# A change to a kernel

A Trainium2 kernel in raw Bass. Each change is traced through the code before it is run; then its result is given, and at the end why.

## The inputs

From the reference program:

~~~python
kernel_name = 'mk_xattn_ffn_d2_seqx_r4_3f2755'
~~~

The reference program's inputs, by name, type and shape:

~~~text
x: float32 [16, 128, 512]
ctx_2048: float32 [16, 128, 512]
L0_xattn_w_in: float32 [384, 128]
L0_xattn_b_in: float32 [384]
L0_xattn_w_out: float32 [128, 128]
L0_xattn_b_out: float32 [128]
L0_xattn_w_ct: float32 [128, 128]
L0_xattn_b_ct: float32 [128]
L0_ffn_weight1: bfloat16 [1408, 512]
L0_ffn_weight2: bfloat16 [1408, 512]
L0_ffn_weight3: bfloat16 [512, 1408]
L1_xattn_wq: float32 [512, 512]
L1_xattn_bq: float32 [512]
L1_xattn_wkv: float32 [1024, 512]
L1_xattn_bkv: float32 [1024]
L1_xattn_wp: float32 [512, 512]
L1_xattn_bp: float32 [512]
L1_ffn_gate_w: float32 [32, 512]
L1_ffn_bias: float32 [32]
L1_ffn_w_gate: float32 [32, 256, 512]
L1_ffn_w_up: float32 [32, 256, 512]
L1_ffn_w_down: float32 [32, 512, 256]
L1_ffn_sg: float32 [256, 512]
L1_ffn_su: float32 [256, 512]
L1_ffn_sd: float32 [512, 256]
~~~

## The kernel

This version passes the check below. Parts that the changes do not touch are left out, as marked.

~~~python
import math
from contextlib import ExitStack
import concourse.bass as bass
from concourse import mybir
ALU = mybir.AluOpType
ACT = mybir.ActivationFunctionType
AX = mybir.AxisListType
F32 = mybir.dt.float32
F16 = mybir.dt.float16
BF16 = mybir.dt.bfloat16
U32 = mybir.dt.uint32
P = 128
NB, S, D = 16, 128, 512
# ... lines 14 to 18 left out
QT = D // P
# ... lines 20 to 49 left out
def phase_layer0_attention(nc, T, I):
# ... lines 51 to 84 left out
    ot = sb("o_t", [P, D], F32)
# ... lines 86 to 171 left out
    MNB = MBLK // P
# ... lines 173 to 176 left out
    with nc.Block() as block:
# ... lines 178 to 400 left out
        def _(pe):
# ... lines 402 to 425 left out
            def scores(u, b, g, c):
# ... lines 427 to 433 left out
                for k in range(2):
                    kt = 2 * kp + k
                    lo, hi, off = chunk_cols(kt)
                    mm = pe.matmul(s[:, k, off:off + hi - lo], kst[0:98, b, h, kt * P:(kt + 1) * P],
                                   qst[0:98, b, h, lo:hi], start=False, stop=(k == 1))
                mm.then_inc(s_s, 1)
            def pv(u, b, g, kp):
# ... lines 441 to 443 left out
                for k in range(2):
                    kt = 2 * kp + k
                    lo, hi, off = chunk_cols(kt)
                    for j in range(4):
                        mm = pe.matmul(O[32 * j:32 * j + 32, lo:hi], va[:, b, kt, 4 * g + j, :],
                                       pt[:, 4 * kp + j, k * WIN + off - kept(kp)[0]:k * WIN + off - kept(kp)[0] + hi - lo],
                                       start=(kt == 0), stop=(kt == QT - 1), skip_group_check=True)
# ... lines 451 to 465 left out
            def ct(i):
# ... lines 467 to 505 left out
            def body(j, i, b, first, last, final):
# ... lines 507 to 550 left out
                for c in range(8):
# ... lines 552 to 594 left out
                    if c == 7 and not first:
                        pe.wait_ge(s_otc, i)
                        ct(i - 1)
# ... lines 598 to 609 left out
            ct(i)
            nf4_sum(NCH - 1, 0, NF_KS)
        @block.vector
        def _(dve):
# ... lines 614 to 653 left out
            def take_max(u, g, c):
# ... lines 655 to 661 left out
                for k in range(2):
                    at = 8 * hp + QT * k + qt
                    op = dve.tensor_tensor_reduce(masked[:, c % 2, k, off:off + hi - lo], M[c % 2][:, k, off:off + hi - lo], mask[:, k, off:off + hi - lo],
                                                  1.0, -3e38, ALU.add, ALU.max, mx[:, g, at:at + 1])
# ... lines 666 to 719 left out
            def block_recip(lo, hi):
                at = slice(lo * MNB, hi * MNB)
                dve.wait_ge(s_am, 1 if lo == 0 else 5)
                chain(dve.tensor_scalar(rsc1[:, at], sc1[:, at], TINY, None, ALU.max))
                chain(dve.reciprocal(rsc1[:, at], rsc1[:, at]))
# ... lines 725 to 852 left out
def attention_weights(nc, ctx):
    sb = lambda n, s, d: ctx.enter_context(nc.sbuf_tensor(n, s, d))
    sem = lambda n: ctx.enter_context(nc.semaphore(n))
# ... lines 856 to 877 left out
def round_attention_weights(dve, W, ident, part):
# ... lines 879 to 882 left out
    elif part == 2:
# ... lines 884 to 887 left out
    elif part < 5:
# ... lines 889 to 893 left out
    elif part < 7:
# ... lines 895 to 897 left out
    elif part == 7:
# ... lines 899 to 903 left out
def phase_layer0_ffn(nc, T, I, W):
    ctx = ExitStack()
    sb = lambda n, s, d: ctx.enter_context(nc.sbuf_tensor(n, s, d))
    sem = lambda n: ctx.enter_context(nc.semaphore(n))
    x, wn, ident, identb, ones = T["x"], T["wn"], T["ident"], T["identb"], T["ones"]
    XS = 2048.0
    GT = 4
# ... lines 911 to 944 left out
    def tile_banks():
        out = []
        for ft in range(0, FT, 2):
            for m in range(2):
                out.append([(m * 5632 + f * D + kt * P, m, f) for f in range(ft, min(ft + 2, FT)) for kt in range(KT)])
        for ft in range(0, FT, 2):
            out.append([(2 * 5632 + kt * FF + f * P, 2, f) for f in range(ft, min(ft + 2, FT)) for kt in range(KT)])
# ... lines 952 to 977 left out
    def copy_rows(copy, bank, gi, t):
        return copy(xt[:, :, :, bass.ds(gi * N + t * P, P)], bank16(bank, F16).rearrange("p (q k c) -> p q k c", q=2, k=KT))
    with nc.Block() as block:
# ... lines 981 to 990 left out
        def _(pe):
            def turn_rows(bank, gi, t):
                pe.wait_ge(s_lo, GT * gi + t + 1)
                for q in range(2):
                    for kt in range(KT):
                        mm = pe.transpose(bank16(bank, F16)[:, (q * KT + kt) * P:(q * KT + kt + 1) * P],
                                          xp[:, t, q, kt * P:(kt + 1) * P], ident16[:])
# ... lines 998 to 1016 left out
            def hidden(n, g, ft, par):
# ... lines 1018 to 1021 left out
                for m, bank in ((0, A[par]), (1, B[par])):
                    for kt in range(KT):
                        for q in range(2):
                            mm = pe.matmul(bank[:], w12[:, m, kt, ft * P:(ft + 1) * P],
                                           xt[:, q, kt, bass.ds(g * N, N)],
                                           start=(kt == 0 and q == 0), stop=(kt == KT - 1 and q == 1))
# ... lines 1028 to 1056 left out
        def _(act):
# ... lines 1058 to 1063 left out
            for p, (what, n, _, _) in enumerate(order):
# ... lines 1065 to 1071 left out
                elif what == "x" and n % 2 == 0:
# ... lines 1073 to 1092 left out
        def _(dve):
# ... lines 1094 to 1096 left out
            def rows(gi, t):
                return x[:, bass.ds(GT * gi + t, 1), :].rearrange("p o d -> p (o d)")
            def row_stats(gi, t):
                ge(dve, s_n, GT * gi)
                dve.bn_stats(stats[:, t, :], rows(gi, t)).then_inc(s_st, 1)
# ... lines 1102 to 1110 left out
            def split_rows(gi, t):
# ... lines 1112 to 1115 left out
                dve.tensor_scalar(xn[:, t % 2, :], rows(gi, t), mv[:, t, 0:1], rstd[:, t, :], ALU.subtract, ALU.mult).then_inc(s_n, 1)
# ... lines 1117 to 1141 left out
            for p, (what, n, _, _) in enumerate(order):
# ... lines 1143 to 1147 left out
                elif what == "x" and n % 2 == 1:
# ... lines 1149 to 1158 left out
            def body(g, last):
                for ft in range(FT):
# ... lines 1161 to 1164 left out
                    else:
                        if ft < GT:
                            row_stats(g + 1, ft)
                        elif ft == GT + 1:
                            invert(g + 1)
                        elif ft > GT + 1 and ft < 2 * GT + 2:
                            split_rows(g + 1, ft - GT - 2)
                if not last:
                    for t in (1, 3):
                        dve.wait_ge(s_xT, GT * (g + 1) + t + 1)
                        copy_rows(dve.tensor_copy, XBANK[t], g + 1, t).then_inc(s_xTd, 1)
                dve.wait_ge(s_o, FT * g + FT + FREE)
                for t in range(GT):
                    dve.scalar_tensor_tensor(out=rows(g, t), in0=O[t][:], scalar=hinv[:, 0:1], in1=rows(g, t),
                                             op0=ALU.mult, op1=ALU.add).then_inc(s_x2, 1)
                for t in range(GT):
                    dve.wait_ge(s_x2, GT * g + GT + t + 1)
                    dve.bn_stats(T["stats"][:, bass.ds(GT * g + t, 1), :].rearrange("p o s -> p (o s)"), rows(g, t)).then_inc(s_st3, 1)
            groups(dve, body)
    ctx.close()
def phase_layer1_attention(nc, T, I, W):
    ctx = ExitStack()
    sb = lambda n, s, d: ctx.enter_context(nc.sbuf_tensor(n, s, d))
    sem = lambda n: ctx.enter_context(nc.semaphore(n))
    x, ident, identb, ones = T["x"], T["ident"], T["identb"], T["ones"]
    H, DH, SCALE = H1, D1, D1 ** -0.5
    GB = 2
    GN = GB * P
    NG = NB // GB
    w_int, w_s, diag, wkv, bqk, bv_row, bp_row = (W[k] for k in ("int", "scale", "diag", "kv", "bqk", "bv", "bp"))
    s_w, s_wr, s_wch = W["s_w"], W["s_wr"], W["s_wch"]
    wq_t = sb("c_wq_t", [P, KT, D], BF16)
    wp_t = sb("c_wp_t", [P, KT, D], BF16)
    wp_row = sb("c_wp_row", [P, D], F32)
    mv = sb("c_mv", [P, NB, 2], F32)
    std = sb("c_std", [P, NB, 1], F32)
    rstd = sb("c_rstd", [P, NB, 1], F32)
    ct = sb("c_ctx_t", [P, 2, KT, GN], F32)
    xn = sb("c_xn", [P, D], F32)
    am = sb("c_am", [P, 2], F32)
    rr = sb("c_rr", [P, 1], F32)
    xq = sb("c_xq", [P, 2, D], BF16)
    sxd = sb("c_sx_diag", [P, 2, P], F32)
    xqt = sb("c_xq_t", [P, KT, GN], BF16)
    sx_row = sb("c_sx_row", [P, GN], F32)
    qs = sb("c_q_scaled", [P, 2, GN], F32)
    qt = sb("c_q_t", [P, 2, KT, GN], F32)
    kbd = sb("c_k_diag", [P, 2, KT, GB, 4, P], F32)
    v = sb("c_v", [P, 2, GB, D], F32)
    nm = sb("c_negmax", [P, 2, 4], F32)
    pr = sb("c_probs", [P, 2, 4, P], F32)
    sm = sb("c_sums", [P, 2, H], F32)
    pt = sb("c_probs_t", [P, 2, 4 * P], F32)
    oc = sb("c_o_t", [P, D], F32)
    rs = sb("c_o_recip", [P, H], F32)
    on = sb("c_o", [P, D], F32)
    oam = sb("c_o_am", [P, 2, 1], F32)
    orr = sb("c_o_rr", [P, 1], F32)
    oq = sb("c_oq", [P, D], BF16)
    oqt = sb("c_oq_t", [P, KT, P], BF16)
    od = sb("c_out", [P, D], F32)
    SB = [ctx.enter_context(nc.psum_tensor(f"c_s{k}", [P, 4, P], F32)) for k in range(2)]
    TB = [ctx.enter_context(nc.psum_tensor(f"c_t{k}", [P, 4 * P], F32)) for k in range(2)]
    OB = ctx.enter_context(nc.psum_tensor("c_ob", [P, D], F32))
    R = [ctx.enter_context(nc.psum_tensor(f"c_r{k}", [P, D], F32)) for k in range(3)]
    s_wT, s_wc, s_wrow = (sem(n) for n in ("c_w_turn", "c_w_copy", "c_w_row"))
    s_ctx = [sem("c_ctx0"), sem("c_ctx1")]
    s_z = sem("c_zero")
    s_st, s_mv, s_std, s_rstd = (sem(n) for n in ("c_bn", "c_mv_done", "c_std_done", "c_rstd_done"))
    s_ch, s_xq = sem("c_quant_step"), sem("c_xq_done")
    s_xqT, s_xqc, s_sx, s_sxc = (sem(n) for n in ("c_xq_turn", "c_xq_copy", "c_sx_row_mm", "c_sx_copy"))
    s_q, s_qs, s_qb, s_k, s_kc, s_v, s_vc = (sem(n) for n in
        ("c_q_mm", "c_q_scale", "c_q_bias", "c_k_mm", "c_k_copy", "c_v_mm", "c_v_copy"))
    s_S, s_nm, s_ex, s_T, s_pc, s_pv = (sem(n) for n in ("c_scores", "c_max", "c_exp", "c_p_turn", "c_p_copy", "c_pv"))
    s_oc, s_on, s_rs, s_om, s_och, s_oq = (sem(n) for n in ("c_o_copy", "c_o_turn", "c_o_rs", "c_o_norm", "c_o_step", "c_oq_done"))
    s_oqT, s_oqc, s_out, s_os, s_x3, s_bp = (sem(n) for n in ("c_oq_turn", "c_oq_copy", "c_out_mm", "c_out_scale", "c_x3", "c_bp_add"))
    def ge(e, s, val):
        if not isinstance(val, int) or val > 0:
            e.wait_ge(s, val)
    def pairs(e, body):
        for k in range(2):
            body(k, k, k == 0, False)
        with nc.Fori(1, NG // 2 - 1, engines=[e.engine], hint_back_edge=True) as t:
            for k in range(2):
                body(2 * t + k, k, False, False)
        for k in range(2):
# ... lines 1251 to 1256 stand in the diff
        return (b[:].rearrange("p a c -> p (a c)") if b in SB else b[:]).bitcast(BF16)
    ctx_t = I["ctx_t"].rearrange("(k p) t -> p k t", p=P)
    with nc.Block() as block:
        @block.sync
        def _(sp):
            def load(g, par):
                ge(sp, s_k, 4 * g - 4)
                ge(sp, s_v, 2 * g - 2)
                sp.dma_start(ct[:, par, :, :], ctx_t[:, :, bass.ds(g * GN, GN)]).then_inc(s_ctx[par], 16)
            load(0, 0)
            def body(g, par, first, last):
                if not last:
                    load(g + 1, 1 - par)
            pairs(sp, body)
        @block.gpsimd
        def _(pool):
            pool.memset(kbd[:], 0.0).then_inc(s_z, 1)
            pool.wait_ge(s_wr, 16 * 5)
            def add_bp(i):
                pool.wait_ge(s_xq, i + 1)
                pool.tensor_tensor(x[:, i, :], x[:, i, :], bp_row[:], ALU.add).then_inc(s_bp, 1)
            with pool.Fori(0, NB) as i:
                add_bp(i)
        @block.tensor
        def _(pe):
            def weight_turn(n):
                m, t = n // KT, n % KT
                if n >= len(WB):
                    pe.wait_ge(s_wc, n - len(WB) + 1)
                for kt in range(KT):
# ... lines 1287 to 1299 stand in the diff
                if half == 0:
                    if bb == 0:
                        ge(pe, s_qs, 2 * g)
                    else:
                        pe.wait_ge(s_kc, 4 * g + 2)
                for kt in (2 * half, 2 * half + 1):
                    mm = pe.matmul(R[1 - bb][:], ct[:, par, kt, bb * P:(bb + 1) * P], wkv[:, kt, D:2 * D],
                                   start=(kt == 0), stop=(kt == KT - 1), skip_group_check=True)
                if half == 1:
                    mm.then_inc(s_v, 1)
            def xq_turn(g, bb):
                if bb == 0:
                    pe.wait_ge(s_vc, 2 * g + 1)
                else:
                    pe.wait_ge(s_xqc, 2 * g + 1)
                pe.wait_ge(s_xq, 2 * g + bb + 1)
                for kt in range(KT):
                    mm = pe.transpose(bank16(R[1])[:, kt * P:(kt + 1) * P], xq[:, bb, kt * P:(kt + 1) * P], identb[:])
                mm.then_inc(s_xqT, 1)
            def sx_rows():
                for bb in range(GB):
                    mm = pe.matmul(R[1][:, GN + bb * P:GN + (bb + 1) * P], ones[:], sxd[:, bb, :], start=True, stop=True)
# ... lines 1322 to 1331 stand in the diff
                        mm = pe.matmul(R[half][:, o * GN:(o + 1) * GN], wq_t[:, kt, ot * P:(ot + 1) * P], xqt[:, kt, :],
                                       start=(kt == 0), stop=(kt == KT - 1))
                mm.then_inc(s_q, 1)
            def piece(g, par, k):
                if k == 0:
                    k_proj(g, par, 0)
                    k_proj(g, par, 1)
                elif k == 1:
                    v_proj(g, par, 0, 0)
                elif k == 2:
                    v_proj(g, par, 0, 1)
                    v_proj(g, par, 1, 0)
                elif k == 3:
                    v_proj(g, par, 1, 1)
                    xq_turn(g, 0)
                elif k == 4:
                    xq_turn(g, 1)
                    sx_rows()
                    k_proj(g, par, 2)
                    k_proj(g, par, 3)
                elif k == 6:
                    q_proj(g, 0)
                elif k == 7:
                    q_proj(g, 1)
            def scores(n, par, bb, ot):
                ge(pe, s_ex, n - 1)
                pe.matmul(SB[ot % 2][:], qt[:, par, ot, bb * P:(bb + 1) * P], kbd[:, par, ot, bb, :, :],
                          start=True, stop=True).then_inc(s_S, 1)
            def turn(n, k):
                pe.wait_ge(s_ex, n + 1)
                ge(pe, s_pc, n - 1)
                for j in range(4):
                    mm = pe.transpose(TB[k % 2][:, j * P:(j + 1) * P], pr[:, k % 2, j, :], ident[:])
                mm.then_inc(s_T, 1)
            def pv(par, bb, ot):
                for j in range(4):
                    mm = pe.matmul(OB[32 * j:32 * j + 32, ot * P:(ot + 1) * P], v[:, par, bb, (4 * ot + j) * DH:(4 * ot + j + 1) * DH],
                                   pt[:, ot % 2, j * P:(j + 1) * P], start=True, stop=True, skip_group_check=True)
                mm.then_inc(s_pv, 1)
            def o_turn(i):
                pe.wait_ge(s_oc, i + 1)
                ge(pe, s_os, i)
                for t in range(KT):
                    mm = pe.transpose(R[2][:, t * P:(t + 1) * P], oc[:, t * P:(t + 1) * P], ident[:])
                mm.then_inc(s_on, 1)
            def oq_turn(i):
                pe.wait_ge(s_oq, i + 1)
                for t in range(KT):
                    mm = pe.transpose(bank16(R[2])[:, t * P:(t + 1) * P], oq[:, t * P:(t + 1) * P], identb[:])
                mm.then_inc(s_oqT, 1)
            def out(i):
                pe.wait_ge(s_oqc, i + 1)
                for t in range(KT):
                    mm = pe.matmul(R[2][:], oqt[:, t, :], wp_t[:, t, :], start=(t == 0), stop=(t == KT - 1))
                mm.then_inc(s_out, 1)
            pe.wait_ge(s_wch, 2)
            for n in range(len(WB)):
                weight_turn(n)
            pe.wait_ge(s_wch, 3)
            for t in range(KT):
                mm = pe.matmul(R[2][:, t * P:(t + 1) * P], ones[:], diag[:, t, :], start=True, stop=True)
            mm.then_inc(s_wrow, 1)
            pe.wait_ge(s_wr, 16 * 5)
            piece(0, 0, 0)
            for n in range(len(WB), 2 * KT):
                weight_turn(n)
            for k in range(1, 8):
                if k == 6:
                    pe.wait_ge(s_wc, KT)
                piece(0, 0, k)
            pe.wait_ge(s_wc, 2 * KT + 1)
            def body(g, par, first, last):
                for bb in range(GB):
                    i = 2 * g + bb
                    par1, bb1 = (par, 0) if bb == 1 else (1 - par, 1)
                    start = first and bb == 0
                    if bb == 0:
                        pe.wait_ge(s_kc, 4 * g + 4)
                        pe.wait_ge(s_vc, 2 * g + 2)
                    for ot in range(KT):
                        n = 4 * i + ot
                        if bb == 0 and ot % 2 == 0:
                            pe.wait_ge(s_qb, 2 * g + ot // 2 + 1)
                        scores(n, par, bb, ot)
                        if ot >= 1:
                            turn(n - 1, ot - 1)
                        elif not start:
                            turn(n - 1, 3)
                        if ot >= 2:
                            if ot == 2:
                                ge(pe, s_oc, i)
                            pe.wait_ge(s_pc, n - 1)
                            pv(par, bb, ot - 2)
                        elif not start:
                            pe.wait_ge(s_pc, n - 1)
                            pv(par1, bb1, ot + 2)
                        if not last:
                            piece(g + 1, 1 - par, 4 * bb + ot)
                        if ot == 0 and not start and not (first and bb == 1):
                            oq_turn(i - 2)
                        if ot == 1 and not start and not (first and bb == 1):
                            out(i - 2)
                        if ot == 2 and not start:
                            o_turn(i - 1)
            pairs(pe, body)
            n = 4 * NB
            turn(n - 1, 3)
            pe.wait_ge(s_pc, n - 1)
            pv(1, 1, 2)
            oq_turn(NB - 2)
            pe.wait_ge(s_pc, n)
            pv(1, 1, 3)
            out(NB - 2)
            o_turn(NB - 1)
            oq_turn(NB - 1)
            out(NB - 1)
        @block.scalar
        def _(act):
            act.wait_ge(s_mv, 1)
            act.activation(std[:], mv[:, :, 1:2], ACT.Sqrt, bias=T["eps"][:, 0:1]).then_inc(s_std, 1)
            act.wait_ge(s_wr, 16 * 5)
            act.mul(bqk[:, 0:KT], bqk[:, 0:KT], SCALE).then_inc(s_std, 1)
            def weight_copy(n):
                m, t = n // KT, n % KT
                act.wait_ge(s_wT, n + 1)
                act.activation((wq_t, wp_t)[m][:, :, t * P:(t + 1) * P],
                               w_bank(n)[:, 0:D].rearrange("p (k c) -> p k c", c=P), ACT.Copy).then_inc(s_wc, 1)
            for n in range(len(WB)):
                weight_copy(n)
# ... lines 1461 to 1471 stand in the diff
                if bb == 0:
                    act.wait_ge(s_xqT, 2 * g + 1)
                else:
                    act.wait_ge(s_sx, g + 1)
                ge(act, s_q, 2 * g)
                act.activation(xqt[:, :, bb * P:(bb + 1) * P], bank16(R[1])[:, 0:D].rearrange("p (k c) -> p k c", c=P),
                               ACT.Copy).then_inc(s_xqc, 1)
            def sx_copy(g):
                ge(act, s_qs, 2 * g)
                act.activation(sx_row[:], R[1][:, GN:2 * GN], ACT.Copy).then_inc(s_sxc, 1)
            def q_bias(g, par, half):
                act.wait_ge(s_qs, 2 * g + half + 1)
                for o in range(2):
                    ot = 2 * half + o
                    op = act.activation(qt[:, par, ot, :], qs[:, o, :], ACT.Identity, bias=bqk[:, ot:ot + 1])
                op.then_inc(s_qb, 1)
            def piece(g, par, k):
                if k == 0:
                    k_copy(g, par, 0)
                elif k == 1:
                    k_copy(g, par, 1)
                elif k == 3:
                    xq_copy(g, 0)
                elif k == 4:
                    xq_copy(g, 1)
                    sx_copy(g)
                    k_copy(g, par, 2)
                elif k == 5:
                    k_copy(g, par, 3)
            def o_copy(i):
                act.wait_ge(s_pv, 4 * i + 4)
                ge(act, s_on, i)
                act.activation(oc[:], OB[:], ACT.Copy).then_inc(s_oc, 1)
            def oq_copy(i):
                act.wait_ge(s_oqT, i + 1)
                ge(act, s_out, i)
                act.activation(oqt[:], bank16(R[2])[:, 0:D].rearrange("p (k c) -> p k c", c=P), ACT.Copy).then_inc(s_oqc, 1)
            for k in range(8):
                piece(0, 0, k)
                if k == 1:
                    for n in range(len(WB), 2 * KT):
                        weight_copy(n)
                    act.wait_ge(s_wrow, 1)
                    act.activation(wp_row[:], R[2][:], ACT.Copy).then_inc(s_wc, 1)
            q_bias(0, 0, 0)
            def body(g, par, first, last):
                for bb in range(GB):
                    i = 2 * g + bb
                    start = first and bb == 0
                    for ot in range(KT):
                        n = 4 * i + ot
                        if ot == 1 and not start and not (first and bb == 1):
                            oq_copy(i - 2)
                        if ot == 3 and bb == 1 and not last:
                            q_bias(g + 1, 1 - par, 0)
                        act.wait_ge(s_nm, n + 1)
                        ge(act, s_T, n - 1)
                        if ot == 0:
                            ge(act, s_rs, i - 1)
                        for j in range(4):
                            op = act.activation(pr[:, ot % 2, j, :], SB[ot % 2][:, j, :], ACT.Exp, bias=nm[:, ot % 2, j:j + 1],
                                                accum_out=sm[:, bb, 4 * ot + j:4 * ot + j + 1])
                        op.then_inc(s_ex, 1)
                        if ot == 0 and bb == 0:
                            q_bias(g, par, 1)
                        if ot == 1 and not start:
                            o_copy(i - 1)
                        if not last:
                            piece(g + 1, 1 - par, 4 * bb + ot)
            pairs(act, body)
            oq_copy(NB - 2)
            o_copy(NB - 1)
            oq_copy(NB - 1)
        @block.vector
        def _(dve):
            for b in range(NB):
                op = dve.bn_aggr(mv[:, b, :], T["stats"][:, b, :])
            op.then_inc(s_mv, 1)
            dve.wait_ge(s_std, 1)
            dve.reciprocal(rstd[:], std[:]).then_inc(s_rstd, 1)
            dve.wait_ge(s_rstd, 1)
            QS = 5
            def row_scale(g, bb):
                i = 2 * g + bb
                c0 = QS * i
                ge(dve, s_sx, g)
                ge(dve, s_xq, i)
                dve.tensor_scalar(xn[:], x[:, i, :], mv[:, i, 0:1], rstd[:, i, :], ALU.subtract, ALU.mult).then_inc(s_ch, 1)
                dve.wait_ge(s_ch, c0 + 1)
                dve.tensor_reduce(am[:, 0:1], xn[:], AX.X, ALU.max, apply_absolute_value=True).then_inc(s_ch, 1)
                dve.wait_ge(s_ch, c0 + 2)
                dve.tensor_scalar(am[:, 1:2], am[:, 0:1], 1.0 / 127.0, 1e-8, ALU.mult, ALU.max).then_inc(s_ch, 1)
                dve.wait_ge(s_ch, c0 + 3)
                dve.reciprocal(rr[:], am[:, 1:2]).then_inc(s_ch, 1)
                dve.tensor_scalar(sxd[:, bb, :], ident[:], am[:, 1:2], None, ALU.mult)
            def row_round(g, bb):
                i = 2 * g + bb
                c0 = QS * i
                dve.wait_ge(s_ch, c0 + 4)
                dve.tensor_scalar(xn[:], xn[:], rr[:, 0:1], RND, ALU.mult, ALU.add).then_inc(s_ch, 1)
                dve.wait_ge(s_ch, c0 + 5)
                dve.tensor_scalar(xq[:, bb, :], xn[:], -RND, None, ALU.add).then_inc(s_xq, 1)
            def v_copy(g, par, bb):
                dve.wait_ge(s_v, 2 * g + bb + 1)
                dve.tensor_tensor(v[:, par, bb, :], R[1 - bb][:], bv_row[:], ALU.add).then_inc(s_vc, 1)
            def q_scale(g, half):
                dve.wait_ge(s_q, 2 * g + half + 1)
                dve.wait_ge(s_sxc, g + 1)
                ge(dve, s_qb, 2 * g + half)
                for o in range(2):
                    ot = 2 * half + o
                    op = dve.scalar_tensor_tensor(out=qs[:, o, :], in0=R[half][:, o * GN:(o + 1) * GN],
                                                  scalar=w_s[:, 0, ot:ot + 1], in1=sx_row[:], op0=ALU.mult, op1=ALU.mult)
                op.then_inc(s_qs, 1)
            def early_piece(g, par, k):
                if k == 3:
                    v_copy(g, par, 0)
                elif k == 4:
                    v_copy(g, par, 1)
            def late_piece(g, k):
                if k == 0:
                    row_scale(g, 0)
                elif k == 1:
                    row_round(g, 0)
                    row_scale(g, 1)
                elif k == 2:
                    row_round(g, 1)
                elif k == 6:
                    q_scale(g, 0)
            def take_max(n, ot):
                dve.wait_ge(s_S, n + 1)
                ge(dve, s_ex, n - 1)
                dve.tensor_reduce(nm[:, ot % 2, :], SB[ot % 2][:], AX.X, ALU.max, negate=True).then_inc(s_nm, 1)
            def p_copy(n, k):
                dve.wait_ge(s_T, n + 1)
                ge(dve, s_pv, n - 1)
                dve.tensor_copy(pt[:, k % 2, :], TB[k % 2][:]).then_inc(s_pc, 1)
            OS = 4
            def o_norm(i, bb):
# ... lines 1611 to 1616 left out
                dve.tensor_tensor(on[:].rearrange("p (h d) -> p h d", d=DH), R[2][:].rearrange("p (h d) -> p h d", d=DH),
# ... lines 1618 to 1632 left out
            def out_scale(i, bb):
                dve.wait_ge(s_out, i + 1)
                ge(dve, s_x3, i)
                dve.scalar_tensor_tensor(out=od[:], in0=R[2][:], scalar=oam[:, bb, 0:1], in1=wp_row[:],
# ... lines 1637 to 1650 left out
            def body(g, par, first, last):
                for bb in range(GB):
                    i = 2 * g + bb
                    start = first and bb == 0
                    for ot in range(KT):
# ... lines 1656 to 1667 left out
                        elif not start:
# ... lines 1669 to 1685 left out
def phase_layer1_moe(nc, T, I, out):
    ctx = ExitStack()
    sb = lambda n, s, d: ctx.enter_context(nc.sbuf_tensor(n, s, d))
    sem = lambda n: ctx.enter_context(nc.semaphore(n))
# ... lines 1690 to 1694 left out
    GT = 4 * P
# ... lines 1696 to 1824 left out
    GB = [ctx.enter_context(nc.psum_tensor(f"d_sg{k}", [P, GT], F32)) for k in range(2)]
# ... lines 1826 to 1831 left out
    XB = [b[:].rearrange("p (t c) -> p t c", t=2) for b in GB]
    H2 = D // 2
    rows_of = [slice(0, S0), slice(0, S1)]
    s_k, s_ch, s_act, s_pos = sem("d_const"), sem("d_route_step"), sem("d_route_act"), sem("d_pos_mm")
# ... lines 1836 to 1855 left out
    with nc.Block() as block:
        @block.gpsimd
        def _(pool):
            pool.iota(ioe[:], [[1, NE]], base=0, channel_multiplier=0, allow_small_or_imprecise_dtypes=True).then_inc(s_k, 1)
            pool.iota(iof[:], [[1, CAP]], base=0, channel_multiplier=0, allow_small_or_imprecise_dtypes=True).then_inc(s_k, 1)
            pool.iota(dump[:], [[S0, 2]], base=NB * P, channel_multiplier=1, allow_small_or_imprecise_dtypes=True).then_inc(s_k, 1)
            pool.memset(oneb[:], 1.0).then_inc(s_k, 1)
            pool.memset(lsb[:], 0.0).then_inc(s_k, 1)
            pool.wait_ge(s_k, 5)
            pool.affine_select(out=tri[:], in_=oneb[:], compare_op=ALU.is_ge, fill=0.0, base=-1,
                               pattern=[[1, P]], channel_multiplier=-1).then_inc(s_k, 1)
            pool.tensor_copy(ios[:], iof[:]).then_inc(s_k, 1)
# ... lines 1868 to 1911 left out
            def body(q, first, build, last):
                if build:
                    quad_vals(q + 2)
                for k in range(4):
# ... lines 1916 to 1918 left out
                    elif not last:
# ... lines 1920 to 1943 left out
        def _(pe):
            def lists_half(q, half):
                pe.wait_ge(s_oh, 2 * q + half + 1)
                if half == 0:
                    pe.wait_ge(s_vq, q + 1)
                    ge(pe, s_lc, q)
                for tl in range(HT):
                    for jj in range(4):
                        mm = pe.matmul(LB[32 * jj:32 * jj + NV, 0:CAP], vq[:, half * HT + tl, jj, :], oh[:, half, tl, jj, :],
                                       start=(half == 0 and tl == 0), stop=(half == 1 and tl == HT - 1), skip_group_check=True)
# ... lines 1954 to 1961 left out
            def shared_gate(j):
                ge(pe, s_si, 2 * j)
                for it in range(IT):
                    for t in range(KT):
                        mm = pe.matmul(GB[it][:], sgu[:, t, it * P:(it + 1) * P], ht[:, t, j * GT:(j + 1) * GT],
# ... lines 1967 to 1982 left out
            def count_earlier():
                pe.wait_ge(s_k, 7)
# ... lines 1985 to 2056 left out
            def body(q, first, build, last):
                for k in range(4):
# ... lines 2059 to 2062 left out
                    elif not last:
# ... lines 2064 to 2073 left out
        def _(act):
# ... lines 2075 to 2080 left out
            def shared_silu(j):
                for it in range(IT):
                    act.wait_ge(s_g, 2 * j + it + 1)
                    ge(act, s_y, 4 * j - 4)
                    act.activation(si[:, j % 2, it, :], GB[it][:], ACT.Silu).then_inc(s_si, 1)
# ... lines 2086 to 2106 left out
            def weigh(e, par):
                for a in range(2):
# ... lines 2109 to 2114 left out
                    else:
                        for k in range(2):
                            part = slice(S1 * k, S1 * k + S1)
                            op = act.activation(yo[1][:, par, k * H2:(k + 1) * H2], YB[1][part, 0:H2], ACT.Copy, scale=weight[part])
                    op.then_inc(s_yo, 1)
            act.wait_ge(s_k, 7)
# ... lines 2121 to 2137 left out
        def _(dve):
# ... lines 2139 to 2156 left out
            def onehots(q, half, tiles):
                if tiles[0] == 0 and not (isinstance(q, int) and q == 0):
                    dve.wait_ge(s_lm, 2 * q + half - 1)
                for tl in tiles:
                    for jj in range(4):
                        op = dve.tensor_scalar(oh[:, half, tl, jj, :], ios[:], pos[:, half * HT + tl, bass.ds(4 * q + jj, 1)],
# ... lines 2163 to 2165 left out
            def list_done(q):
# ... lines 2167 to 2178 left out
                for k in range(2):
                    lanes = slice(S1 * k, S1 * k + S1)
# ... lines 2181 to 2213 left out
            dve.wait_ge(s_k, 7)
# ... lines 2215 to 2259 left out
            def body(q, first, build, last):
                for k in range(4):
# ... lines 2262 to 2273 left out
                    elif build and k == 2:
# ... lines 2275 to 2277 left out
def build(nc, I, out, stop=9):
    with ExitStack() as ctx:
# ... lines 2280 to 2290 left out
        with nc.sbuf_tensor("nf4_w", [P, WCOL], BF16) as wn, ExitStack() as ahead:
            T["wn"] = wn
            phase_layer0_attention(nc, T, I)
            W = attention_weights(nc, ahead)
# ... lines 2295 to 2307 left out
def host_layout(inp):
# ... lines 2309 to 2313 left out
    rows = np.concatenate([turn, P + turn, 2 * P + np.arange(P)])
    tiles = lambda w: c(w.transpose(0, 2, 1).reshape(w.shape[0], -1, P, w.shape[1]).transpose(0, 2, 1, 3))
    return {
        "x": c(a["x"]),
        "ctx": c(a["ctx_2048"]),
        "w_in_t": c(wi[rows].T),
        "b_in": c(bi[rows].reshape(3, P).T),
# ... lines 2321 to 2348 left out
    I = {k[3:]: nc.dram_tensor(k, v.shape, mybir.dt.from_np(v.dtype), kind="ExternalInput").ap() for k, v in arrays.items()}
# ... lines 2350 to 2353 left out
~~~

## The check

Each version is built for the chip and then run in the instruction-level simulator with its race detector on. The run must end, and the outputs must be finite and agree with the reference within bounds. A version can fail by a data race, a semaphore race, a deadlock, NaN or inf, wrong values, a read of memory that it has not written, or a refusal by the build. The simulator fills memory that was never written with NaN and refuses most reads of bytes that still belong to an earlier tile.

## Change 1, to the kernel above

~~~diff
--- before.py
+++ after.py
@@ -1251,6 +1251,8 @@
             body(NG - 2 + k, k, False, k == 1)
     def bank16(r):
         return r[:].bitcast(BF16)
+    def k_at(ot):
+        return (R[1], slice(0, GN)) if ot == 3 else (R[0], slice((ot % 2) * GN, (ot % 2 + 1) * GN))
     WB = SB + TB + [OB]
     def w_bank(n):
         b = WB[n % len(WB)]
@@ -1287,13 +1289,17 @@
                     mm = pe.transpose(w_bank(n)[:, kt * P:(kt + 1) * P], w_int[:, m, t, kt * P:(kt + 1) * P], identb[:])
                 mm.then_inc(s_wT, 1)
             def k_proj(g, par, ot):
+                bank, at = k_at(ot)
                 if ot == 0:
                     pe.wait_ge(s_ctx[par], 8 * (g - par) + 16)
                     ge(pe, s_qs, 2 * g - 1)
                 elif ot == 2:
                     pe.wait_ge(s_vc, 2 * g + 2)
+                elif ot == 3:
+                    pe.wait_ge(s_xqc, 2 * g + 2)
+                    pe.wait_ge(s_sxc, g + 1)
                 for kt in range(KT):
-                    mm = pe.matmul(R[0][:, (ot % 2) * GN:(ot % 2 + 1) * GN], wkv[:, kt, ot * P:(ot + 1) * P], ct[:, par, kt, :],
+                    mm = pe.matmul(bank[:, at], wkv[:, kt, ot * P:(ot + 1) * P], ct[:, par, kt, :],
                                    start=(kt == 0), stop=(kt == KT - 1))
                 mm.then_inc(s_k, 1)
             def v_proj(g, par, bb, half):
@@ -1322,10 +1328,9 @@
                 mm.then_inc(s_sx, 1)
             def q_proj(g, half):
                 if half == 0:
+                    pe.wait_ge(s_kc, 4 * g + 3)
+                else:
                     pe.wait_ge(s_kc, 4 * g + 4)
-                    pe.wait_ge(s_xqc, 2 * g + 2)
-                else:
-                    pe.wait_ge(s_sxc, g + 1)
                 for o in range(2):
                     ot = 2 * half + o
                     for kt in range(KT):
@@ -1461,11 +1466,12 @@
             act.wait_ge(s_z, 1)
             act.wait_ge(s_std, 2)
             def k_copy(g, par, ot):
-                act.wait_ge(s_k, 4 * g + ot + 2 - ot % 2)
+                bank, at = k_at(ot)
+                act.wait_ge(s_k, 4 * g + max(ot + 1, 2))
                 for j in range(4):
                     rows = slice(32 * j, 32 * j + 32)
                     op = act.activation(kbd[rows, par, ot, :, j, :],
-                                        R[0][rows, (ot % 2) * GN:(ot % 2 + 1) * GN].rearrange("p (b m) -> p b m", b=GB),
+                                        bank[rows, at].rearrange("p (b m) -> p b m", b=GB),
                                         ACT.Identity, bias=bqk[rows, KT + ot:KT + ot + 1])
                 op.then_inc(s_kc, 1)
             def xq_copy(g, bb):
~~~

### Trace

1. The diff, hunk by hunk.
 - `k_at(ot)` is new. ot 0, 1 and 2 map to `R[0]` halves; ot 3 maps to `R[1]` columns 0:256.
 - `k_proj` writes through `bank[:, at]`. ot 3 adds waits `s_xqc >= 2g+2` and `s_sxc >= g+1`.
 - `q_proj` half 0 now waits `s_kc >= 4g+3`, and half 1 waits `s_kc >= 4g+4`. Its `s_xqc` and `s_sxc` waits are gone.
 - `k_copy` waits `s_k >= 4g + max(ot+1, 2)` and reads the mapped bank.

2. Legality of the new operand. `R[1]` is [128, 512] F32, one 2 KiB bank. Columns 0:256 hold GN = 256 outputs, the same shape as before. The ACT read is a 32-row slice of 256 columns viewed as (b=2, m=128). `ot` is a Python integer, so `max` is resolved at build. `k_at` is defined before the blocks that call it. This is legal.

3. Who still owns `R[1]` when `k_proj(g,par,3)` writes? Earlier users in group g are `v_proj` bb 0, both `xq_turn` calls (bf16 0:512, which is fp32 columns 0:256) and `sx_rows` (columns 256:512).
 - The DVE read by `v_copy(g,par,0)` ends at `s_vc = 2g+1`. `xq_turn(g,0)` waits for that, and k_proj 2 for 2g+2.
 - The ACT reads end at `s_xqc = 2g+2` and `s_sxc = g+1`, both awaited right before the write.
 No ACT or DVE access to that bank remains, so the bank collision the Trainium skill's PSUM page describes cannot occur here.

4. Does the earlier `k_copy(2)` collide? Its wait falls from 4g+4 to 4g+3; for g=0, 3. It reads `R[0]` after k_proj 2 completes, while PE may run k_proj 3 in `R[1]`, a different bank. The next `R[0]` writer is `q_proj(g,0)`, which waits `s_kc >= 4g+3`, exactly `k_copy(2)`. For ot 0 and 1 the threshold stays 4g+2, so both matmul groups in `R[0]` finish before ACT reads either.

5. `k_copy(3)` reads `R[1]` at `s_k >= 4g+4`. `q_proj(g,0)` may run meanwhile, but writes only `R[0]`. `q_proj(g,1)` writes `R[1]` after `s_kc >= 4g+4`. The bank is free then.

6. Removed waits: who orders the `xqt` reads in `q_proj`? `pe.wait_ge(s_xqc, 2g+2)` now sits in k_proj 3, piece 4, earlier on the PE queue than piece 6. The `s_sxc` wait for columns 256:512 is there too. Both orders survive.

7. Next group. `k_proj(g+1,·,0)` needs `s_qs >= 2g+1`, so `q_scale(g,0)` has read `R[0]`. `v_proj(g+1,·,0,0)` needs `s_qs >= 2g+2`, freeing `R[1]`. `v_proj` bb 1 needs `s_kc >= 4(g+1)+2`, still ot 0 and 1. Every later wait on kc, such as 4g+4 in the body, keeps its count of four per group.

8. Could `kbd` be overwritten too early? `k_copy(g,par,2)` reuses the slot of group g-2. PE issued those `scores` before k_proj 2. The Trainium skill's TensorE page has matmuls complete in program order, so `s_k = 4g+3` covers them.

9. Accumulation bits. k_proj 3 starts with `start=True` in `R[1]`, clearing bits where `v_proj` bb 0 and the `sx_rows` groups are already closed. The open groups of `v_proj` span pieces 1–2 and 2–3, before piece 4. No sum is lost.

10. Does the new wait close a cycle in the prologue? PE piece 4 issues `xq_turn(0,1)`, `sx_rows`, k_proj 2, then waits for 2 and 1. ACT runs `xq_copy(0,1)` on `s_sx >= 1`, then `sx_copy(0)`, both before `k_copy(2)`. No ACT step ahead needs k_proj 3. Progress follows.

11. In the body, g=0 prefetches group 1: piece 4 falls at i=1, ot=0, n=4. ACT reaches its piece after exp(4), needing `s_nm >= 5` and `s_T >= 3`. PE issued scores(4) and turn(3) before the piece. `sx_copy(1)` needs `s_qs >= 2`, the already awaited group-0 q_scale. A middle trip g=5 has n=44: `s_T >= 43`, already met by earlier turns. PE work postponed behind the wait is `oq_turn(i-2)`, consumed by ACT only at ot 1, and scores(n+1), which `take_max(n+1)` consumes. Neither feeds exp(n). DVE's body order is partly left out, but turn(n) required exp(n) already. The last prefetch, g+1=7, has the same order; the last body has no pieces.

12. Semaphores. `s_xqc` and `s_sxc` are raised only by ACT, `s_k` only by PE, in queue order, so no threshold is met by a different producer.

13. Weighing. The riskiest access is k_proj 3 into `R[1]`; it is closed by `pe.wait_ge(s_xqc, 2 * g + 2)` and `pe.wait_ge(s_sxc, g + 1)`. No fault was found, so a pass is expected.

Verdict before the run: it passes the check (chance of passing: 93 in 100).

### Result

The version passed the check. It also gave the right result on a Trainium2 chip.

## Why change 1 passed

A near version failed with a data race:

~~~text
PsumBankConflict: PSUM bank conflict (core 0): Activation READ(c_r0) and the earlier PE WRITE(c_r0) both use PSUM bank 5, partitions 0-31, and nothing orders them: the earlier instruction is PE instruction #3859 and engine Activation is only synchronized with PE instructions through #3855.
Prior Instruction I-6186 :  PE Matmult out=[dt.float32@c_r0_set+256:[[512, 128], [1, 256]]] in=[dt.float32@c_ctx_t_set+768:[[2048, 128], [1, 256]], dt.float32@c_wkv_set+3200:[[4096, 128], [1, 128]]] start_tensor_calc=False stop_tensor_calc=True tile_size=(128, 128) tile_position=(0, 0)  update:S[c_k_mm]++1
[cut]
~~~

From that version to this one (the hunks that bear on the fault; 7 others are left out):

~~~diff
--- before.py
+++ after.py
@@ -1463,9 +1467,10 @@
             act.wait_ge(s_std, 2)
             def k_copy(g, par, ot):
-                act.wait_ge(s_k, 4 * g + ot + 1)
+                bank, at = k_at(ot)
+                act.wait_ge(s_k, 4 * g + max(ot + 1, 2))
                 for j in range(4):
                     rows = slice(32 * j, 32 * j + 32)
                     op = act.activation(kbd[rows, par, ot, :, j, :],
-                                        R[0][rows, (ot % 2) * GN:(ot % 2 + 1) * GN].rearrange("p (b m) -> p b m", b=GB),
+                                        bank[rows, at].rearrange("p (b m) -> p b m", b=GB),
                                         ACT.Identity, bias=bqk[rows, KT + ot:KT + ot + 1])
                 op.then_inc(s_kc, 1)
~~~

The tightest place is bank `R[0]`: `k_proj` for ot 0 and 1 fills its two halves, and ACT reads the first half. The PSUM skill page says a PE write and an ACT read of one bank and quadrant collide even at disjoint columns. `act.wait_ge(s_k, 4 * g + max(ot + 1, 2))` makes `k_copy` for ot 0 wait for 4g+2, so both writes are complete.

The near version waited `4 * g + ot + 1`, which is 4g+1 for ot 0. Its message fits exactly. The PE write is at `c_r0_set+256`, and the weight offset 3200 = 3 × 1024 + 128 means kt 3, ot 1. ACT is synchronized through #3855, four matmuls before #3859, so it had only awaited ot 0. The message does not print the ACT instruction; it is likely `k_copy` for ot 0.

The same wait in the near version also left `k_copy` for ot 2 (4g+3) beside `k_proj` for ot 3 in `R[0]`; no run shows that pair. In the passing version ot 3 goes to `R[1]`, after `s_xqc >= 2g+2` and `s_sxc >= g+1`, and `q_proj` half 0 waits for 4g+3 before rewriting `R[0]`. The kernel before the change held both pairs apart with `ot + 2 - ot % 2`.

The trace in hindsight. The forecast was right. Step 4 decided it: the threshold for ot 0 and 1 stays 4g+2, "so both matmul groups in `R[0]` finish before ACT reads either", and ot 2 at 4g+3 reads `R[0]` while ot 3 writes `R[1]`. The near run confirms the first half of that reasoning. Steps 3 and 5 close `R[1]`, and step 6 finds the waits taken from `q_proj` earlier on the PE queue. 

Step 11 rested partly on left-out DVE lines, and it did not list ACT's `ge(act, s_rs, i - 1)` among the waits before the piece. The passing run settles the deadlock doubt in steps 10 and 11.

To carry over. When a copy's wait is relaxed to start after its own matmul group, check whether another matmul group still writes the same PSUM bank and quadrant at that semaphore value, even in different columns.
